# A change to a kernel

A Trainium2 kernel in Tile for eight cores. Each change is traced through the code before it is run; then its result is given, and at the end why.

## The inputs

From the reference program:

~~~python
kernel_name = 'mk_adj_resnorm_d2_adj_r2_eb8da8'
~~~

The reference program's inputs, by name, type and shape, before any split over the cores:

~~~text
x: bfloat16 [5120, 64]
adj: bfloat16 [5120, 5120]
L0_gnn_W_u: bfloat16 [64, 64]
L0_gnn_diag_u: bfloat16 [2048]
L0_gnn_par_u: bfloat16 [2]
L0_gnn_W_i: bfloat16 [64, 64]
L0_gnn_diag_i: bfloat16 [3072]
L0_gnn_par_i: bfloat16 [2]
L0_gnn_ln_gamma: bfloat16 [64]
L0_gnn_ln_beta: bfloat16 [64]
L1_gnn_weight: bfloat16 [4, 64, 64]
L1_gnn_bias: bfloat16 [64]
~~~

## The kernel

This version passes the check below.

~~~python
from concourse import mybir, bass
from concourse.masks import make_identity
BF = mybir.dt.bfloat16
F32 = mybir.dt.float32
ALU = mybir.AluOpType
ACTF = mybir.ActivationFunctionType
AX = mybir.AxisListType
ENG = mybir.EngineType
HOLD = 12
EARLY = 28
HEAD = {29: (0, 0, 0), 30: (0, 1, 0), 31: (0, 0, 1), 32: (0, 1, 1)}
CORES = ("core_a", "core_b", "hbm")
def input_shard_spec():
    return {"adj": (CORES, None), "x": (CORES, None)}
def kernel(tc, ins, outs):
    nc = tc.nc
    with tc.sbuf_pool(name="sb", bufs=1) as sb, tc.sbuf_pool(name="wk", bufs=2) as wk, tc.psum_pool(
        name="ps", bufs=1
    ) as ps:
        ex = lambda n: [sb.tile([128, 8, 64], BF, name=f"{n}{t}") for t in range(5)]
        bufs = [ex(n) for n in ("zr", "zv", "va", "vb", "vc", "every")]
        shared = [r[:] for rr in bufs for r in rr]
        with tc.collective(replica_groups=[list(range(8))], shared_outs=shared, sems=30) as cc:
            with tc.manual_schedule(engines={ENG.PE, ENG.Activation, ENG.DVE, ENG.SP, ENG.Pool}):
                body(tc, nc, ins, outs[0], sb, wk, ps, cc, bufs)
def body(tc, nc, ins, out, sb, wk, ps, cc, bufs):
    zr, zv, va, vb, vc, every = bufs
    vecs = [zv, va, vb, vc]
    adj = ins["adj"]
    def obank(b):
        return ps.tile([128, 512], F32, name=f"o{b}", tag=f"o{b}", bufs=1)
    def sbank(k):
        return ps.tile([128, 512], F32, name=f"s{k}", tag=f"s{k}", bufs=1)
    turn = [0]
    def small():
        turn[0] += 1
        return sbank(turn[0] % 3)
    mm = nc.tensor.matmul
    V, S, P = nc.vector, nc.scalar, nc.gpsimd
    DR = sb.tile([64, 128], BF, name="DR")
    XO = sb.tile([128, 5, 64], BF, name="XO")
    Wst = sb.tile([128, 64], BF, name="Wst")
    par = sb.tile([128, 2], BF, name="par")
    A = sb.tile([128, 5, 5120], BF, name="A")
    av = adj[:, :].rearrange("(t i) c -> i t c", t=5)
    ld = nc.sync.dma_start
    def ldA(g0, g1, t0=0, t1=5):
        return ld(out=A[:, t0:t1, 128 * g0 : 128 * g1], in_=av[:, t0:t1, 128 * g0 : 128 * g1])
    ldA(0, 2)
    ld(out=DR[0:16, :], in_=ins["L0_gnn_diag_u"][:].rearrange("(g i) -> g i", i=128))
    ld(out=DR[16:40, :], in_=ins["L0_gnn_diag_i"][:].rearrange("(g i) -> g i", i=128))
    ld(out=XO[:], in_=ins["x"][:, :].rearrange("(t i) f -> i t f", t=5))
    ldA(2, 4)
    ldA(4, 6)
    ld(out=par[0:64, :], in_=ins["L0_gnn_par_u"][:].unsqueeze(0).broadcast_to([64, 2]))
    ld(out=par[64:128, :], in_=ins["L0_gnn_par_i"][:].unsqueeze(0).broadcast_to([64, 2]))
    for a, b in ((6, 8), (8, 10), (10, 14), (14, 18)):
        ldA(a, b)
    late = lambda **k: P.dma_start(**k)
    ident = sb.tile([128, 128], BF, name="ident")
    make_identity(nc, ident[:])
    late(out=Wst[0:64, :], in_=ins["L0_gnn_W_u"][:, :])
    late(out=Wst[64:128, :], in_=ins["L0_gnn_W_i"][:, :])
    WK = sb.tile([128, 4, 64], BF, name="WK")
    gam = sb.tile([128, 64], BF, name="gam")
    bet = sb.tile([128, 64], BF, name="bet")
    bia = sb.tile([128, 64], BF, name="bia")
    late(out=WK[0:64], in_=ins["L1_gnn_weight"][:, :, :].rearrange("k i o -> i k o"))
    late(out=WK[64:128], in_=ins["L1_gnn_weight"][:, :, :].rearrange("k i o -> i k o"))
    late(out=gam[:], in_=ins["L0_gnn_ln_gamma"][:].unsqueeze(0).broadcast_to([128, 64]))
    late(out=bet[:], in_=ins["L0_gnn_ln_beta"][:].unsqueeze(0).broadcast_to([128, 64]))
    late(out=bia[64:65, :], in_=ins["L1_gnn_bias"][:].unsqueeze(0))
    XB = sb.tile([128, 5, 64], F32, name="XB")
    RM = sb.tile([128, 3, 64], F32, name="RM")
    RC = sb.tile([128, 3, 64], BF, name="RC")
    w3m = sb.tile([128, 64], F32, name="w3m")
    rs = sb.tile([128, 3], F32, name="rs")
    X1T1 = sb.tile([128, 5, 128], BF, name="X1T1")
    T2P = sb.tile([128, 5, 128], BF, name="T2P")
    lo, hi = slice(0, 64), slice(64, 128)
    P.memset(RM[:], 0.0)
    P.memset(T2P[:], 0.0)
    P.memset(T2P[:, :, 64:65], 1.0)
    eps = sb.tile([128, 1], F32, name="eps")
    warm = sb.tile([128, 1], F32, name="warm")
    DU = sb.tile([128, 40], BF, name="DU")
    DI = sb.tile([128, 40], BF, name="DI")
    zero = sb.tile([128, 128], BF, name="zero")
    V.memset(zero[:], 0.0)
    heat = obank(4)
    for _ in range(22):
        mm(heat[:, 0:128], lhsT=zero[:], rhs=zero[:], start=True, stop=True)
    V.memset(eps[:], 1e-5)
    eps2 = sb.tile([128, 1], F32, name="eps2")
    V.memset(eps2[:], 1e-5 / 4096)
    V.memset(DU[:], 0.0)
    V.memset(DI[:], 0.0)
    S.activation(out=warm[:], in_=eps[:], func=ACTF.Sqrt, bias=eps[:], scale=1.0)
    pid = V.partition_id()
    AT = sb.tile([128, 40, 640], BF, name="AT")
    tev = [None] * 40
    def do_T(g):
        if g < EARLY:
            bank = obank(g % 5)
        else:
            k = (g - EARLY) % 5
            bank = obank(k + 2) if k < 3 else sbank(k - 2)
        ptb = bank[:].bitcast(BF)
        for t in range(5):
            nc.tensor.transpose(ptb[:, 128 * t : 128 * t + 128], A[:, t, 128 * g : 128 * g + 128], ident[:])
        tev[g] = (S.copy if g % 2 == 0 else V.tensor_copy)(out=AT[:, g, :], in_=ptb[:, 0:640])
    dps = small()
    nc.tensor.transpose(dps[:].bitcast(BF)[:, 0:40], DR[0:40, :], ident[0:40, 0:40])
    V.tensor_copy(out=DU[:, 0:16], in_=dps[:].bitcast(BF)[:, 0:16])
    V.tensor_copy(out=DI[:, 16:40], in_=dps[:].bitcast(BF)[:, 16:40])
    do_T(0)
    xps = small()[:].bitcast(BF)
    XOT = sb.tile([64, 5, 128], BF, name="XOT")
    for t in range(5):
        nc.tensor.transpose(xps[0:64, 128 * t : 128 * t + 128], XO[:, t, :], ident[:])
    S.copy(out=XOT[:], in_=xps[0:64, 0:640].rearrange("a (t b) -> a t b", t=5))
    XS = sb.tile([128, 5, 128], BF, name="XS")
    for j, D in enumerate((DU, DI)):
        V.tensor_tensor(
            out=XS[:, :, 64 * j : 64 * j + 64],
            in0=XO[:],
            in1=D[:, bass.ds(pid * 5, 5)].unsqueeze(2).broadcast_to([128, 5, 64]),
            op=ALU.mult,
        )
    Cm = sb.tile([64, 64], BF, name="Cm")
    V.tensor_scalar(out=Cm[:], in0=ident[0:64, 0:64], scalar1=1.0 / 64, scalar2=None, op0=ALU.subtract)
    do_T(1)
    xps2 = small()[:].bitcast(BF)
    XST = sb.tile([128, 5, 128], BF, name="XST")
    for t in range(5):
        nc.tensor.transpose(xps2[:, 128 * t : 128 * t + 128], XS[:, t, :], ident[:])
    V.tensor_copy(out=XST[:], in_=xps2[:, 0:640].rearrange("a (t b) -> a t b", t=5))
    wsum = sb.tile([128, 1], F32, name="wsum")
    wmean = sb.tile([128, 1], F32, name="wmean")
    p01 = sb.tile([128, 1], F32, name="p01")
    Wsc = sb.tile([128, 64], BF, name="Wsc")
    V.reduce_sum(out=wsum[:], in_=Wst[:], axis=AX.X)
    V.tensor_scalar(out=wmean[:], in0=wsum[:], scalar1=1.0 / 64, scalar2=None, op0=ALU.mult)
    V.tensor_tensor(out=p01[:], in0=par[:, 0:1], in1=par[:, 1:2], op=ALU.mult)
    V.tensor_scalar(
        out=Wsc[:], in0=Wst[:], scalar1=wmean[:], scalar2=p01[:], op0=ALU.subtract, op1=ALU.mult
    )
    for n in range(2, 6):
        do_T(n)
    EO = sb.tile([128, 5, 64], BF, name="EO")
    epsum = small()
    for t in range(5):
        mm(epsum[:, 64 * t : 64 * t + 64], lhsT=XOT[:, t, :], rhs=Cm[:], start=t == 0, stop=False, skip_group_check=True)
    for t in range(5):
        mm(epsum[:, 64 * t : 64 * t + 64], lhsT=XST[:, t, :], rhs=Wsc[:], start=False, stop=True, skip_group_check=True)
    V.tensor_copy(out=EO[:], in_=epsum[:, 0:320].rearrange("a (t f) -> a t f", t=5))
    zbank = [None] * 5
    ZS = sb.tile([128, 5, 8, 64], BF, name="ZS")
    ZM = sb.tile([128, 5, 64], BF, name="ZM")
    def do_Z(g):
        j, q = divmod(g, 8)
        if q == 0:
            zbank[j] = sbank(2 - j if j < 2 else (2 if j == 3 else 0))
        for t in range(5):
            mm(
                zbank[j][:, 64 * q : 64 * q + 64],
                lhsT=A[:, t, 128 * g : 128 * g + 128],
                rhs=EO[:, t, :],
                start=q == 0 and t == 0,
                stop=t == 4,
                skip_group_check=True,
            )
        if q == 7:
            S.copy(out=ZS[:, j], in_=zbank[j][:].rearrange("a (p f) -> a p f", p=8))
            inc = cc.remote_dma_broadcast_einops(
                zr[j][:], ZS[:, j], remote_sem=cc.sems[j], rearrange="R P S F -> S P R F"
            )
            cc.wait_inc(cc.sems[j], inc, acquire=[zr[j][:]])
    def share(k, t, src):
        sem = cc.sems[5 + 5 * k + t]
        inc = cc.remote_dma_broadcast_einops(vecs[k][t][:], src, remote_sem=sem, repeat="R P F -> S P R F")
        cc.wait_inc(sem, inc, acquire=[vecs[k][t][:]])
    def zsum(j):
        with nc.allow_low_precision(reason="sum of eight in f32, rounded once"):
            V.reduce_sum(out=ZM[:, j, :], in_=zr[j][:].rearrange("a q f -> a f q"), axis=AX.X)
        share(0, j, ZM[:, j, :])
    def params1():
        P.tensor_tensor(out=RM[lo, 0, :], in0=WK[lo, 0, :], in1=WK[lo, 2, :], op=ALU.subtract)
        P.tensor_scalar(out=w3m[hi], in0=WK[hi, 3, :], scalar1=-3.0, scalar2=None, op0=ALU.mult)
        P.tensor_tensor(out=RM[hi, 0, :], in0=WK[hi, 1, :], in1=w3m[hi], op=ALU.add)
        P.tensor_scalar(out=RM[lo, 1, :], in0=WK[lo, 3, :], scalar1=4.0, scalar2=None, op0=ALU.mult)
        P.tensor_scalar(out=RM[lo, 2, :], in0=WK[lo, 2, :], scalar1=2.0, scalar2=None, op0=ALU.mult)
        P.tensor_copy(out=RM[64:65, 2, :], in_=bia[64:65, :])
    XC = sb.tile([128, 5, 64], F32, name="XC")
    xs = sb.tile([128, 5], F32, name="xs")
    def params2():
        V.scalar_tensor_tensor(
            out=XB[:],
            in0=XO[:],
            scalar=2.0,
            in1=bet[:].unsqueeze(1).broadcast_to([128, 5, 64]),
            op0=ALU.mult,
            op1=ALU.add,
        )
        V.reduce_sum(out=xs[:], in_=XB[:], axis=AX.X)
        V.reduce_sum(out=rs[:], in_=RM[:], axis=AX.X)
        for dst, src, sm, n in ((XC, XB, xs, 5), (RC, RM, rs, 3)):
            V.scalar_tensor_tensor(
                out=dst[:],
                in0=sm[:].unsqueeze(2).broadcast_to([128, n, 64]),
                scalar=-1.0 / 64,
                in1=src[:],
                op0=ALU.mult,
                op1=ALU.add,
            )
    banks = [[None] * 5 for _ in range(4)]
    st = {}
    def unit(k, b, c):
        ent = banks[k][b]
        if ent is None:
            ent = banks[k][b] = [obank(b), True]
        for q in range(8):
            g = 8 * c + q if k == 0 else 5 * q + c
            mm(
                ent[0][:, 0:64],
                lhsT=AT[:, g, 128 * b : 128 * b + 128],
                rhs=vecs[k][c][:, q, :],
                start=ent[1],
                stop=True,
                skip_group_check=True,
            )
            ent[1] = False
    zn = 0
    for n in range(6, 40):
        do_T(n)
        lead = min(6, max(0, (n - 8) // 4))
        while n >= 8 and zn <= min(39, (n + lead) | 1):
            do_Z(zn)
            zn += 1
        if n == 19:
            params1()
        if n == 28:
            params2()
        g = n + HOLD
        if 18 <= g < 40 and g % 2 == 0:
            d = ldA(g, g + 2)
            if g < 34:
                tc.add_manual_dep(
                    d.ins,
                    tev[n].ins.name,
                    mybir.DependencyInfo(mybir.DependencyClass.Sync, mybir.DependencyReason.DATA),
                    reason="keep the queue short for the exchanges",
                )
        for j, m in enumerate((17, 20, 27, 33)):
            if n == m:
                zsum(j)
        if n == 36:
            zsum(4)
        if n in HEAD:
            unit(*HEAD[n])
    RAB, R3, R2 = (RC[:, k, :] for k in range(3))
    ev = []
    at = lambda time, fn: ev.append((time, len(ev), fn))
    aux = []
    def product(k, now, arrive, on_done):
        left = [set(range(5)) - {c for x, y, c in HEAD.values() if (x, y) == (k, b)} for b in range(5)]
        done = [None] * 5
        while any(left):
            while aux and aux[0][0] <= now:
                _, d, fn = aux.pop(0)
                at(now, fn)
                now += d
            for b in range(5):
                cs = [c for c in sorted(left[b], key=lambda c: arrive[c]) if arrive[c] <= now]
                if cs:
                    at(now, lambda b=b, c=cs[0]: unit(k, b, c))
                    left[b].remove(cs[0])
                    now += 0.265
                    if not left[b]:
                        done[b] = now
                        on_done(b, now)
                    break
            else:
                now = min([arrive[c] for b in range(5) for c in left[b]] + [a[0] for a in aux])
        return now, done
    def pe_task(time, dur, fn):
        aux.append((time, dur, fn))
        aux.sort(key=lambda a: a[0])
    def meansq(src, key):
        junk = wk.tile([128, 64], F32, name="junk", bufs=2)
        sd = wk.tile([128, 1], F32, name="sd", bufs=8)
        st["i", key] = S.activation(out=junk[:], in_=src, func=ACTF.Square, scale=0.125, accum_out=sd[:])
        st[key] = sd
    def root(key, scale=1.0, bias=eps):
        sd = st[key]
        st["r", key] = S.activation(out=sd[:], in_=sd[:], func=ACTF.Sqrt, bias=bias[:], scale=scale)
    def recip(key):
        V.reciprocal(out=st[key][:], in_=st[key][:])
    def lnA(t):
        hg = st["hg", t] = wk.tile([128, 64], F32, name="hg", bufs=3)
        mh = st["mh", t] = wk.tile([128, 1], F32, name="mh", bufs=3)
        V.scalar_tensor_tensor(
            out=hg[:],
            in0=banks[0][t][0][:, 0:64],
            scalar=1.0 / 64,
            in1=gam[:],
            op0=ALU.mult,
            op1=ALU.mult,
            accum_out=mh[:],
        )
    def lnB(t):
        y = st["y", t] = wk.tile([128, 64], F32, name="y", bufs=3)
        nm = st["nm", t] = wk.tile([128, 1], F32, name="nm", bufs=3)
        sd = st["A", t]
        V.scalar_tensor_tensor(
            out=y[:], in0=st["hg", t][:], scalar=sd[:], in1=XC[:, t, :], op0=ALU.mult, op1=ALU.add
        )
        V.tensor_scalar(
            out=nm[:], in0=st["mh", t][:], scalar1=sd[:], scalar2=-1.0 / 64, op0=ALU.mult, op1=ALU.mult
        )
    def lnS(t):
        junk = wk.tile([128, 64], F32, name="junk", bufs=2)
        sd = st["B", t] = wk.tile([128, 1], F32, name="sd", bufs=8)
        S.activation(
            out=junk[:], in_=st["y", t][:], func=ACTF.Square, bias=st["nm", t][:], scale=1.0, accum_out=sd[:]
        )
    T3 = sb.tile([128, 5, 64], BF, name="T3")
    X1, T1, T2 = X1T1[:, :, 0:64], X1T1[:, :, 64:128], T2P[:, :, 0:64]
    XT = sb.tile([128, 5, 128], BF, name="XT")
    V2T = sb.tile([128, 5, 128], BF, name="V2T")
    def lnC(t):
        V.tensor_scalar(
            out=X1[:, t, :],
            in0=st["y", t][:],
            scalar1=st["nm", t][:],
            scalar2=st["B", t][:],
            op0=ALU.add,
            op1=ALU.mult,
        )
        share(1, t, X1[:, t, :])
    def transp(src, dst, ts):
        pt = small()[:].bitcast(BF)
        n = len(ts)
        for k, t in enumerate(ts):
            nc.tensor.transpose(pt[:, 128 * k : 128 * k + 128], src[:, t, :], ident[:])
        S.copy(out=dst[:, ts[0] : ts[0] + n, :], in_=pt[:, 0 : 128 * n].rearrange("a (t b) -> a t b", t=n))
    def evac(k, t, dst):
        V.tensor_copy(out=dst[:, t, :], in_=banks[k][t][0][:, 0:64])
    arr = [[None] * 5 for _ in range(4)]
    last = [-9.0]
    def x1_done(t, now):
        c0 = last[0] = max(now + 0.1, last[0] + 1.30)
        at(c0, lambda: meansq(banks[0][t][0][:, 0:64], ("A", t)))
        at(c0 + 0.20, lambda: lnA(t))
        at(c0 + 0.20, lambda: root(("A", t), 1.0 / 4096, eps2))
        at(c0 + 0.55, lambda: recip(("A", t)))
        at(c0 + 0.75, lambda: lnB(t))
        at(c0 + 1.10, lambda: lnS(t))
        at(c0 + 1.30, lambda: root(("B", t), 1.0 / 64))
        at(c0 + 1.62, lambda: recip(("B", t)))
        at(c0 + 1.82, lambda: lnC(t))
        arr[1][t] = c0 + 3.2
    end, done = product(0, 0.0, [0, 0, 0, 0, 0.5], x1_done)
    def t1_done(t, now):
        at(now + 0.1, lambda: (evac(1, t, T1), share(2, t, T1[:, t, :])))
        arr[2][t] = now + 1.8
    end, done = product(1, end, arr[1], t1_done)
    def w3(t):
        h = small()
        mm(h[:, 0:64], lhsT=V2T[:, t, :], rhs=R3, start=True, stop=True)
        V.tensor_copy(out=T3[:, t, :], in_=h[:, 0:64])
        share(3, t, T3[:, t, :])
    def t2_done(t, now):
        at(now + 0.1, lambda: evac(2, t, T2))
        pe_task(now + 0.5, 0.07, lambda: transp(T2P, V2T, [t]))
        pe_task(now + 1.25, 0.04, lambda: w3(t))
        arr[3][t] = now + 2.8
    pe_task(arr[2][4] + 0.1, 0.33, lambda: transp(X1T1, XT, range(5)))
    end, done = product(2, end, arr[2], t2_done)
    def rest(t):
        if banks[3][t] is None:
            banks[3][t] = [obank(t), True]
        b = banks[3][t]
        for l, r in (
            (ident[:], X1[:, t, :]),
            (XT[:, t, :], RAB),
            (V2T[:, t, :], R2),
        ):
            mm(b[0][:, 0:64], lhsT=l, rhs=r, start=b[1], stop=True, skip_group_check=True)
            b[1] = False
    mine = [sb.tile([128, 64], BF, name=f"mine{t}") for t in range(5)]
    ov = out[:, :].rearrange("(p t i) f -> i p t f", p=8, i=128, t=5)
    def fin3(t):
        sd = st["F", t]
        recip(("F", t))
        st["fin", t] = V.tensor_scalar(
            out=mine[t][:], in0=banks[3][t][0][:, 0:64], scalar1=sd[:], scalar2=None, op0=ALU.mult
        )
        sem = cc.sems[25 + t]
        inc = cc.remote_dma_broadcast_einops(every[t][:], mine[t][:], remote_sem=sem, repeat="R P F -> S P R F")
        cc.wait_inc(sem, inc, acquire=[every[t][:]])
    lastf = [-9.0]
    def t3_done(t, now):
        now = lastf[0] = max(now, lastf[0] + 0.45)
        at(now + 0.10, lambda: meansq(banks[3][t][0][:, 0:64], ("F", t)))
        at(now + 0.45, lambda: root(("F", t)))
        at(now + 0.80, lambda: fin3(t))
    for t in range(5):
        pe_task(done[4] + 2.0 + 0.01 * t, 0.1, lambda t=t: rest(t))
    end, done = product(3, end, arr[3], t3_done)
    assert not aux
    for _, _, fn in sorted(ev, key=lambda e: e[:2]):
        fn()
    for t in range(5):
        d = nc.sync.dma_start(out=ov[:, :, t, :], in_=every[t][:])
        if t in (1, 2):
            first = st["fin", 3] if t == 1 else st["r", ("F", 4)]
            tc.add_manual_dep(
                d.ins,
                first.ins.name,
                mybir.DependencyInfo(mybir.DependencyClass.Sync, mybir.DependencyReason.DATA),
                reason="a send goes before this store",
            )
~~~

## The check

Each version is built for the chip and then run in the instruction-level simulator with its race detector on. The run must end, and the outputs must be finite and agree with the reference within bounds. A version can fail by a data race, a semaphore race, a deadlock, NaN or inf, wrong values, a read of memory that it has not written, or a refusal by the build. The simulator fills memory that was never written with NaN and refuses most reads of bytes that still belong to an earlier tile. Tile gives a tile its slot at its first write; tiles of one tag take their slots in the order in which the code first writes them, while other ready work may be reordered; a deadlock over slots is found when the kernel is built. The race detector takes semaphore waits and drains, with what follows from them, as order. Queue order serves between TensorE's matmuls and transposes, except in the row-tile case below; on another engine it does not order a compute instruction's write after an earlier compute instruction's read, whatever the distance. It also counts as data races, when nothing orders them, two engines on one PSUM bank and 32-partition quadrant, reads included; two matmuls from different row tiles of one tiling mode into one bank and quadrant; and two Pool instructions in which different Q7 cores both read or both write the same 16 partitions, the cores being counted from each operand's start partition. A wait on an engine's compute instruction covers its earlier compute instructions. Most reads of SBUF or PSUM bytes last written under another tensor's name are refused, padding included.

## Change 1, to the kernel above

~~~diff
--- before.py
+++ after.py
@@ -8,7 +8,7 @@
 ENG = mybir.EngineType
 HOLD = 12
 EARLY = 28
-HEAD = {29: (0, 0, 0), 30: (0, 1, 0), 31: (0, 0, 1), 32: (0, 1, 1)}
+HEAD = {}
 CORES = ("core_a", "core_b", "hbm")
 def input_shard_spec():
     return {"adj": (CORES, None), "x": (CORES, None)}
@@ -65,11 +65,12 @@
     gam = sb.tile([128, 64], BF, name="gam")
     bet = sb.tile([128, 64], BF, name="bet")
     bia = sb.tile([128, 64], BF, name="bia")
-    late(out=WK[0:64], in_=ins["L1_gnn_weight"][:, :, :].rearrange("k i o -> i k o"))
-    late(out=WK[64:128], in_=ins["L1_gnn_weight"][:, :, :].rearrange("k i o -> i k o"))
-    late(out=gam[:], in_=ins["L0_gnn_ln_gamma"][:].unsqueeze(0).broadcast_to([128, 64]))
-    late(out=bet[:], in_=ins["L0_gnn_ln_beta"][:].unsqueeze(0).broadcast_to([128, 64]))
-    late(out=bia[64:65, :], in_=ins["L1_gnn_bias"][:].unsqueeze(0))
+    def late_loads():
+        nc.sync.dma_start(out=WK[0:64], in_=ins["L1_gnn_weight"][:, :, :].rearrange("k i o -> i k o"))
+        nc.sync.dma_start(out=WK[64:128], in_=ins["L1_gnn_weight"][:, :, :].rearrange("k i o -> i k o"))
+        nc.sync.dma_start(out=gam[:], in_=ins["L0_gnn_ln_gamma"][:].unsqueeze(0).broadcast_to([128, 64]))
+        nc.sync.dma_start(out=bet[:], in_=ins["L0_gnn_ln_beta"][:].unsqueeze(0).broadcast_to([128, 64]))
+        nc.sync.dma_start(out=bia[64:65, :], in_=ins["L1_gnn_bias"][:].unsqueeze(0))
     XB = sb.tile([128, 5, 64], F32, name="XB")
     RM = sb.tile([128, 3, 64], F32, name="RM")
     RC = sb.tile([128, 3, 64], BF, name="RC")
@@ -203,16 +204,19 @@
             op1=ALU.add,
         )
         V.reduce_sum(out=xs[:], in_=XB[:], axis=AX.X)
+        center(XC, XB, xs, 5)
+    def params3():
         V.reduce_sum(out=rs[:], in_=RM[:], axis=AX.X)
-        for dst, src, sm, n in ((XC, XB, xs, 5), (RC, RM, rs, 3)):
-            V.scalar_tensor_tensor(
-                out=dst[:],
-                in0=sm[:].unsqueeze(2).broadcast_to([128, n, 64]),
-                scalar=-1.0 / 64,
-                in1=src[:],
-                op0=ALU.mult,
-                op1=ALU.add,
-            )
+        center(RC, RM, rs, 3)
+    def center(dst, src, sm, n):
+        V.scalar_tensor_tensor(
+            out=dst[:],
+            in0=sm[:].unsqueeze(2).broadcast_to([128, n, 64]),
+            scalar=-1.0 / 64,
+            in1=src[:],
+            op0=ALU.mult,
+            op1=ALU.add,
+        )
     banks = [[None] * 5 for _ in range(4)]
     st = {}
     def unit(k, b, c):
@@ -233,14 +237,14 @@
     zn = 0
     for n in range(6, 40):
         do_T(n)
-        lead = min(6, max(0, (n - 8) // 4))
+        lead = 2 if n >= 37 else 0
         while n >= 8 and zn <= min(39, (n + lead) | 1):
             do_Z(zn)
             zn += 1
-        if n == 19:
+        if n == 28:
+            late_loads()
+        if n == 39:
             params1()
-        if n == 28:
-            params2()
         g = n + HOLD
         if 18 <= g < 40 and g % 2 == 0:
             d = ldA(g, g + 2)
@@ -346,21 +350,43 @@
         S.copy(out=dst[:, ts[0] : ts[0] + n, :], in_=pt[:, 0 : 128 * n].rearrange("a (t b) -> a t b", t=n))
     def evac(k, t, dst):
         V.tensor_copy(out=dst[:, t, :], in_=banks[k][t][0][:, 0:64])
+    at(0.3, params2)
+    at(9.0, params3)
     arr = [[None] * 5 for _ in range(4)]
-    last = [-9.0]
-    def x1_done(t, now):
-        c0 = last[0] = max(now + 0.1, last[0] + 1.30)
-        at(c0, lambda: meansq(banks[0][t][0][:, 0:64], ("A", t)))
-        at(c0 + 0.20, lambda: lnA(t))
-        at(c0 + 0.20, lambda: root(("A", t), 1.0 / 4096, eps2))
-        at(c0 + 0.55, lambda: recip(("A", t)))
-        at(c0 + 0.75, lambda: lnB(t))
-        at(c0 + 1.10, lambda: lnS(t))
-        at(c0 + 1.30, lambda: root(("B", t), 1.0 / 64))
-        at(c0 + 1.62, lambda: recip(("B", t)))
-        at(c0 + 1.82, lambda: lnC(t))
-        arr[1][t] = c0 + 3.2
-    end, done = product(0, 0.0, [0, 0, 0, 0, 0.5], x1_done)
+    def list_schedule(chains):
+        free = {"A": 0.0, "V": 0.0}
+        at_op = [0] * len(chains)
+        ready = [c[0] for c in chains]
+        while True:
+            best = None
+            for i, (_, ops) in enumerate(chains):
+                if at_op[i] < len(ops):
+                    e, d, lag, fn = ops[at_op[i]]
+                    key = (max(free[e], ready[i]), i)
+                    if best is None or key < best[0]:
+                        best = (key, i)
+            if best is None:
+                return ready
+            (s, i), _ = best
+            e, d, lag, fn = chains[i][1][at_op[i]]
+            at(s, fn)
+            free[e] = s + d
+            ready[i] = s + d + lag
+            at_op[i] += 1
+    def x1_chain(t):
+        return [
+            ("A", 0.20, 0.0, lambda: meansq(banks[0][t][0][:, 0:64], ("A", t))),
+            ("A", 0.19, 0.0, lambda: root(("A", t), 1.0 / 4096, eps2)),
+            ("V", 0.20, 0.0, lambda: lnA(t)),
+            ("V", 0.08, 0.12, lambda: recip(("A", t))),
+            ("V", 0.33, 0.13, lambda: lnB(t)),
+            ("A", 0.33, 0.0, lambda: lnS(t)),
+            ("A", 0.19, 0.14, lambda: root(("B", t), 1.0 / 64)),
+            ("V", 0.08, 0.12, lambda: recip(("B", t))),
+            ("V", 0.22, 0.0, lambda: lnC(t)),
+        ]
+    end, done = product(0, 0.0, [0, 0, 0, 0, 0.5], lambda t, now: None)
+    arr[1] = [e + 1.25 for e in list_schedule([(done[t] + 0.2, x1_chain(t)) for t in range(5)])]
     def t1_done(t, now):
         at(now + 0.1, lambda: (evac(1, t, T1), share(2, t, T1[:, t, :])))
         arr[2][t] = now + 1.8
~~~

### Trace

1. The hunks, in order.
 - `HEAD = {}`: no `unit` call runs inside the transpose loop. It touches `left` in `product` and tags o0 and o1.
 - `late_loads`: five loads (WK twice, gam, bet, bia) leave the Pool queue for `nc.sync`, inside a function.
 - `params2` keeps XB, xs and XC; `params3` takes rs and RC; `center` is the shared helper.
 - The loop: `lead` becomes 2 from n = 37 and 0 before it; `late_loads` runs at 28 and `params1` at 39.
 - `at(0.3, params2)` and `at(9.0, params3)`; `x1_done` gives way to `list_schedule` over `x1_chain`. Tags junk, sd, hg, mh, y, nm.

2. HEAD. With it empty, `left` holds all five c for every b, so product 0 issues 25 units. Each b starts with `[obank(b), True]`, so its first matmul carries start. Last users of the o banks in the loop: do_T(25) and do_T(26) on o0 and o1; g = 38 gives k = 0, so o2; g = 39 gives o3; g = 35 gives o4. Each is copied out by `tev[g]` right after its transposes, before any unit. No slot cycle arises. `if n in HEAD` is simply never true.

3. Late loads. Are WK, gam, bet and bia written before they are read? `late_loads()` is called at n = 28. The readers are `params1` at n = 39 (WK, bia), `params2` at event 0.3 (bet) and `lnA` (gam), all later in code. Tile tracks these tiles, so the DMA semaphores are waited on. Partition ranges are unchanged. Closed.

4. params. `center` is defined after `params2` but before any call, so the name resolves. `RM` is memset early and filled at n = 39; `params3` reads it at event 9.0. Its first consumer is `w3`, which uses R3. Product 0 lasts 25 × 0.265 = 6.625, and product 1 adds another 25 units from there, reaching at least 13.25, so product 2 and `w3` come after 9.0. `rest` is later still. XC is written at 0.3; the first `lnB` follows done[0] = 1.325. Closed.

5. Chains. Product 0 finishes b at about 1.325, 2.65, 3.975, 5.3 and 6.625. A chain takes about 2.3, so two or so overlap. hg, mh, y and nm have three slots each: hg of t = 3 is first written near 5.9, while hg of t = 0 is read by `lnB` near 2.5 to 2.8. nm and y of t = 0 end at lnC, near 3.9. sd has eight slots against ten tiles; the ninth comes long after the first is finished. junk has two slots and no reader.

6. Does `unit(1, b, ·)` claim o-b before `lnA(b)` is issued? Product 1 starts at 6.625 on b = 0, then b = 1 and b = 2 from about 7.7. For b = 4 the chain starts at 6.825 and lnA comes near 7.2 to 7.5, while unit(1,4,·) is past 8. The order holds. Each `lnA`, being last of the two readers, precedes its bank's new tile.

7. The loop's `lead`, by hand. The condition is `zn <= min(39, (n + lead) | 1)`.
 - n = 8: limit 9, do_Z 0 to 9, so j = 0 completes (g = 7).
 - n = 14: limit 15, j = 1 completes. n = 22: limit 23, j = 2. n = 30: limit 31, j = 3.
 - n = 36: limit 37, so do_Z(36) and do_Z(37); zn is 38.
 - n = 37: lead 2, limit 39, do_Z(38) and do_Z(39); j = 4 completes here.
 In the old code n = 32 had lead 6 and limit 39, so j = 4 completed at n = 32.

8. Banks under the new pace. zbank 3 is s2, used for g = 24 to 31 and evacuated by `S.copy` at n = 30; do_T(32) takes s2 afterwards. zbank 4 is s0, which no do_T uses (`sbank(k - 2)` gives s1 or s2). No slot trouble. A columns 38 and 39 are loaded by `ldA` at n = 26, before do_Z(38).

9. Are the sums still behind their exchanges? `enumerate((17, 20, 27, 33))` gives zsum 0 to 3 at n = 17, 20, 27 and 33, against broadcasts at 8, 14, 22 and 30: fine. Then `if n == 36: zsum(4)` is untouched. At n = 36 only do_Z(37) has been issued, and the broadcast into `zr[4]` with its `cc.wait_inc(cc.sems[4], inc, acquire=[zr[4][:]])` sits under `if q == 7`, reached at g = 39 in n = 37.

10. So `V.reduce_sum(out=ZM[:, 4, :], in_=zr[4]...)` is emitted before the only instructions that write or acquire `zr[4]`. Nothing else writes that tile: apart from the `bufs` list and `shared_outs`, `zr` appears only in `do_Z` and `zsum`, and no memset covers it. The schedule is manual on DVE, so the reduce goes in code order, without a wait on sems[4]. Tile cannot add a dependency on a later write; it can only make that write wait for this read. The reduce thus reads bytes nobody wrote, on every core and every schedule where it precedes the peers' arrivals.

11. What follows downstream if the read is let through: NaN fill would go into ZM[:, 4], be shared by `share(0, 4, ...)` and reach product 0 as `vecs[0][4]`. Could it be a race first? Peers' writes into `zr[4]` against this read may be unordered; whether the ready handshake covers the read is not in the printed lines. A peer's send needs its own do_Z(39), later in code than the read, so the read tends to come first in time. Could the build refuse it? `zr[4]` is handed to `shared_outs`, so it has an address; the Trainium skill does not say more.

12. Weighing. Steps 2 to 6 and 8 hold up. The fault in steps 9 and 10 is certain: `zsum(4)` at n = 36 precedes the delivery at n = 37. The forecast is a refusal for a read of never-written memory in `zr[4]`; NaN on the way is the next likeliest label, then a race with the peers' writes.

Verdict before the run: it reads memory that it has not written, or goes out of bounds (chance of passing: 3 in 100).

### Result

The version read memory that it had not written, or went out of bounds.

~~~text
concourse.bass_interp.WorkerFailure: Worker process crashed during simulation: 1 (exit code 1), 3 (exit code 1), 5 (exit code 1), 7 (exit code 1), 8 (exit code 1)
Worker 1 raised RuntimeError: Attempt to read data for sbuf tensor zr4_107 (id: 10) accessed memory that's uninitialized
(The other workers' errors are in this exception's `raised`, and on stderr.)
~~~

## Trying a fix

Steps 9 and 10 found this fault. The message names sbuf tensor `zr4_107` on worker 1, that is `zr[4]`, read by `zsum(4)` at n = 36, while its send and `cc.wait_inc(cc.sems[4], ...)` come only with `do_Z(39)` at n = 37.

~~~diff
--- before.py
+++ after.py
@@ -259,5 +259,5 @@
             if n == m:
                 zsum(j)
-        if n == 36:
+        if n == 39:
             zsum(4)
         if n in HEAD:
~~~

At n = 39 the sum follows `do_Z(39)`, so it waits for the announced count on `cc.sems[4]`. Each core's send needs only work placed before its sum, so no cycle forms. Sums 0 to 3 already follow their exchanges, and product 0 reads `vecs[0][4]` only after the loop. Tile and space counts stay the same. The risk left is a fault that the crash hid in the moved loads, `params3` or the new chains; their recounted order holds. Chance of passing: 90 in 100.

The patched version passed the check.

The patch cures the fault: `zsum(4)` now follows the announcement, and no check is loosened. The run confirms the whole patched kernel, not each hunk alone, and it was not run on a chip. All of the change stays. In code order n = 37 would already do, since `do_Z(39)` precedes the sum in that pass; n = 39 also puts the sum behind the last copies of the loop and `params1`. The other four sums need no mending.

## Why change 1 failed

A settled fact decides: of the accesses to the acquired buffers, `cc.wait_inc` delays only this core's later reads and writes, so a read placed earlier in code does not wait for the arrivals. Before the change `lead` was 6 at n = 32 and announced the last exchange four passes ahead of its sum. On a chip the Vector engine could sum bytes that the peers' pushes had not yet reached, and `share(0, 4, ...)` would send that sum to all cores.

The trace in hindsight. The forecast was right, by the real cause; steps 7, 9 and 10 decided it.

Two steps hold false numbers, all harmless. Step 5: "read by `lnB` near 2.5 to 2.8"; `list_schedule` puts that `lnB` at 2.315 to 2.645. Its "hg of t = 3 is first written near 5.9" ignores busy engines; the recount gives 6.525. Its "ten tiles" of `sd` leave out the five that `meansq` writes for the keys `("F", t)`; the kernel writes fifteen. Step 6: "b = 1 and b = 2 from about 7.7"; `unit(1, 1, 0)` falls at 6.89, because chunk 1 arrives only at 7.045; b = 2 is right. `lnA(1)`, at 3.855, is still earlier.

On step 11's doubts the result shows that the build accepted the kernel and that the uninitialized read stopped the run; whether a race with the pushes was there as well it does not show. The patched version shows neither NaN nor a race, its reduce following the acquire.

To carry over. When a change slows or shifts the loop that issues sends, recompute for each hard-coded consumer index the pass in which the last send and its `cc.wait_inc` are emitted; the consumer must come later in code, since the acquire covers only later reads and writes.
